# A change to a kernel

A Trainium2 kernel in raw Bass. Each change is traced through the code before it is run; then its result is given, and at the end why.

## The inputs

From the reference program:

~~~python
kernel_name = 'mk_prb_d1_jaxref_r8_336b27'
_drawn_inputs = setup_inputs
def setup_inputs(seed: int=0):
    np.random.seed(seed)
    _w = jnp.asarray
    def _L0_attn_setup():
        import jax, jax.numpy as jnp
        import numpy as np
        EPS = 1e-06
        def _rmsnorm(x, scale):
            var = jnp.mean(jnp.square(x), axis=-1, keepdims=True)
            return x * jax.lax.rsqrt(var + EPS) * scale
        key = jax.random.key(seed)
        ks = jax.random.split(key, 6)
        B, S, D, H, Dh = (2, 256, 128, 16, 64)
        x = jax.random.normal(ks[0], (B, S, D), dtype=jnp.float32)
        norm_scale = jnp.ones((D,), dtype=jnp.float32)
        wq = jax.random.normal(ks[1], (D, H, Dh), dtype=jnp.float32) / np.sqrt(D)
        wk = jax.random.normal(ks[2], (D, H, Dh), dtype=jnp.float32) / np.sqrt(D)
        wv = jax.random.normal(ks[3], (D, H, Dh), dtype=jnp.float32) / np.sqrt(D)
        w_out = jax.random.normal(ks[4], (H, Dh, D), dtype=jnp.float32) / np.sqrt(H * Dh)
        b_out = jnp.zeros((D,), dtype=jnp.float32)
        return {'x': x, 'norm_scale': norm_scale, 'wq': wq, 'wk': wk, 'wv': wv, 'w_out': w_out, 'b_out': b_out}
    _L0_attn_in = _L0_attn_setup()
    def _L0_ffn_setup():
        import jax, jax.numpy as jnp
        import numpy as np
        EMB, HID, E, TOPK = (128, 512, 8, 2)
        key = jax.random.key(seed)
        ks = jax.random.split(key, 10)
        s = 0.02
        return {'x': jax.random.normal(ks[0], (4, 256, EMB), jnp.float32), 'rw1': s * jax.random.normal(ks[1], (EMB, HID), jnp.float32), 'rb1': jnp.zeros((HID,), jnp.float32), 'rw2': s * jax.random.normal(ks[2], (HID, E), jnp.float32), 'rb2': jnp.zeros((E,), jnp.float32), 'w1': s * jax.random.normal(ks[3], (E, EMB, HID), jnp.float32), 'b1': jnp.zeros((E, HID), jnp.float32), 'w2': s * jax.random.normal(ks[4], (E, HID, EMB), jnp.float32), 'b2': jnp.zeros((E, EMB), jnp.float32)}
    _L0_ffn_in = _L0_ffn_setup()
    _d = {'L0_attn_x': _L0_attn_in['x'], 'L0_attn_norm_scale': _L0_attn_in['norm_scale'], 'L0_attn_wq': _L0_attn_in['wq'], 'L0_attn_wk': _L0_attn_in['wk'], 'L0_attn_wv': _L0_attn_in['wv'], 'L0_attn_w_out': _L0_attn_in['w_out'], 'L0_attn_b_out': _L0_attn_in['b_out'], 'L0_ffn_rw1': _L0_ffn_in['rw1'], 'L0_ffn_rb1': _L0_ffn_in['rb1'], 'L0_ffn_rw2': _L0_ffn_in['rw2'], 'L0_ffn_rb2': _L0_ffn_in['rb2'], 'L0_ffn_w1': _L0_ffn_in['w1'], 'L0_ffn_b1': _L0_ffn_in['b1'], 'L0_ffn_w2': _L0_ffn_in['w2'], 'L0_ffn_b2': _L0_ffn_in['b2']}
    _x0 = _d['L0_attn_x']
    _d['L0_attn_x'] = jax.random.normal(jax.random.fold_in(jax.random.key(seed), 1), (16, 512, 128), dtype=_x0.dtype)
    del _x0
    return _d
def setup_inputs(seed=0):
    import zlib
    import numpy as np
    out = dict(_drawn_inputs(seed))
    spreads = {'L0_attn_norm_scale': (1.0, 0.2),
     'L0_attn_b_out': (0.0, 0.1),
     'L0_ffn_rb1': (0.0, 0.277),
     'L0_ffn_rb2': (0.0, 0.1),
     'L0_ffn_b1': (0.0, 0.46),
     'L0_ffn_b2': (0.0, 0.1)}
    factors = {}
    for name, (base, spread) in spreads.items():
        noise = np.random.default_rng([zlib.crc32(name.encode()), seed]).standard_normal(out[name].shape)
        drawn = base * np.exp(spread * noise) if base else spread * noise
        out[name] = jnp.asarray(drawn.astype(out[name].dtype))
    for name, factor in factors.items():
        out[name] = (out[name] * factor).astype(out[name].dtype)
    return out
~~~

## The kernel

This version passes the check below. Parts that the changes do not touch are left out, as marked.

~~~python
from contextlib import ExitStack
import numpy as np
import concourse.bass as bass
from concourse import mybir
F32 = mybir.dt.float32
F32R = mybir.dt.float32r
ALU = mybir.AluOpType
ACT = mybir.ActivationFunctionType
AX = mybir.AxisListType
P = 128
D = 128
S = 512
H = 16
DH = 64
HP = H // 2
QT = S // P
E = 8
HID = 512
NC = HID // P
SLOTS = H * QT
LAG = 6
# ... lines 22 to 28 stand in the diff
        self.count = {}
        self.value = {}
    def add(self, engine, make, needs=(), name=None, step=1, sem=None):
        key = None
        if name is not None:
            key = sem or (engine + "_" + name[0])
            self.count[key] = self.count.get(key, 0) + step
            self.value[name] = (key, self.count[key])
        self.items[engine].append((make, [self.value[n] for n in needs if n is not None], key, step))
    def emit(self, engine, eng, sems):
        seen = {}
        for make, needs, key, step in self.items[engine]:
            for sem, value in needs:
                if seen.get(sem, 0) < value:
                    eng.wait_ge(sems[sem], value)
                    seen[sem] = value
# ... lines 45 to 51 stand in the diff
        def sb(name, shape, dt=F32):
            return ctx.enter_context(nc.sbuf_tensor(name, shape, dt))
        xin = sb("xin", [P, NX, QT, D])
        idn = sb("idn", [P, P])
        low = sb("low", [P, E * E])
        WQ = [sb("WQhi", [P, H * DH], F32R), sb("WQlo", [P, H * DH], F32R)]
        WK = [sb("WKhi", [P, H * DH], F32R), sb("WKlo", [P, H * DH], F32R)]
# ... lines 59 to 72 stand in the diff
        sqi = sb("sqi", [P, 2 * QT])
        sqo = sb("sqo", [P, 2 * QT])
        XT = [sb("XThi", [P, S], F32R), sb("XTlo", [P, S], F32R)]
        HT = [sb("HThi", [P, S], F32R), sb("HTlo", [P, S], F32R)]
        V = sb("V", [P, QT, H * DH])
        QS = sb("QS", [P, 4, S], F32R)
        KS = sb("KS", [P, 4, 2, S], F32R)
        PR = sb("PR", [P, NP, S])
# ... lines 81 to 87 stand in the diff
        RI = sb("RI", [P, 2, QT, 2])
        RX = sb("RX", [P, QT, P])
        RB = sb("RB", [P, S])
# ... lines 91 to 102 stand in the diff
        turn = {"S": 0, "T": 0}
        def ring(name, banks):
            b = banks[turn[name] % len(banks)]
            turn[name] += 1
            return b
        add = q.add
        xv = x.rearrange("(b t p) d -> b p t d", t=QT, p=P)
        ov = out.rearrange("(b t p) d -> b p t d", t=QT, p=P)
        def load(name, dst, src):
# ... lines 112 to 124 stand in the diff
        load("wq", wq_s, wq)
# ... lines 126 to 132 stand in the diff
        load("r2", R2[:].rearrange("p a b -> p (a b)"), rw2)
        load("rb2", RB2[:], rb2)
        load("rb1", RB1[:], rb1)
# ... lines 136 to 142 stand in the diff
                    stats(b, k)
            elif part == 0:
                for t in range(QT):
                    add("dve", lambda e, t=t: e.bn_stats(bn[:, t, :], xin[:, b % NX, t, :]),
                        needs=[("x", b), ("ln", b - 1, "mv") if b else None], name=("ln", b, "bn"))
            elif part == 1:
# ... lines 149 to 151 left out
            elif part == 2:
# ... lines 153 to 172 left out
        def make_rows(b, ks=(1, 0)):
            for k in ks:
                for t in range(QT):
                    add("dve", lambda e, k=k, t=t: e.tensor_scalar(
                        rows[:, k, t, :], xin[:, b % NX, t, :], mv[:, t, 0:1], sqo[:, k * QT + t:k * QT + t + 1],
                        ALU.subtract, ALU.mult),
                        needs=[("sqrt", b), ("T", b - 1, SLOTS - 1) if b else None],
                        name=("rows", b) if k == 0 else ("hrows", b))
        def turn_rows(b, k):
            bk = GB if k else MB
            for t in range(QT):
                add("pe", lambda e, t=t: e.transpose(bank[bk][:, t * P:(t + 1) * P], rows[:, k, t, :], idn[:]),
                    needs=[("hrows" if k else "rows", b), ("load", "id"), freed.get(bk)], name=("hT" if k else "xT", b))
            T = HT if k else XT
# ... lines 187 to 193 stand in the diff
                add("dve", lambda e: e.scalar_tensor_tensor(T[1][:], bank[bk][:], NS[:], T[0][:],
                                                            ALU.mult, ALU.subtract),
                    needs=[(name, b, 0)], name=(name, b, 1))
            else:
                add("dve", lambda e: e.tensor_copy(T[0][:], bank[bk][:]), needs=[("xT", b), old], name=(name, b, 0))
                add("dve", lambda e: e.tensor_tensor(T[1][:], bank[bk][:], T[0][:], ALU.subtract),
                    needs=[(name, b, 0)], name=(name, b, 1))
            freed[bk] = (name, b, 1)
# ... lines 202 to 209 left out
        def split_weights(name, src, T, n, scale=1.0, on="pool"):
            for c in range(n) if isinstance(n, int) else n:
                s = slice(c * 512, (c + 1) * 512)
                add("act", lambda e, s=s: e.mul(T[0][:, s], src[:, s], scale), needs=[("load", name)], name=("whi", name, c))
                if on == "dve":
                    add("dve", lambda e, s=s: e.scalar_tensor_tensor(
                        T[1][:, s], src[:, s], scale, T[0][:, s], ALU.mult, ALU.subtract),
                        needs=[("whi", name, c)], name=("wlo", name, c))
                    continue
                if scale != 1.0:
                    add("pool", lambda e, s=s: e.tensor_scalar(src[:, s], src[:, s], scale, None, ALU.mult),
# ... lines 221 to 229 stand in the diff
        split_weights("wk", wk_s, WK, [0], on="dve")
        split_weights("wq", wq_s, WQ, [0], DH ** -0.5, on="dve")
        turn_rows(0, 1)
        def values(b, ts=range(QT)):
            for t in ts:
                for f in range(2):
                    bk = ring("S", SR)
                    add("pe", lambda e, t=t, f=f, bk=bk: three(
                        e, bank[bk][:], halves(HT, slice(None), slice(t * P, (t + 1) * P)),
                        halves(WV, slice(None), slice(f * 512, (f + 1) * 512))),
                        needs=[("hTs", b, 1), ("wlo", "wv", f), freed.get(bk)], name=("V", b, t, f))
                    eng = "act" if f else "dve"
                    copy = (lambda e, o, i: e.copy(o, i)) if f else (lambda e, o, i: e.tensor_copy(o, i))
                    add(eng, lambda e, t=t, f=f, bk=bk, copy=copy: copy(e, V[:, t, f * 512:(f + 1) * 512], bank[bk][:]),
                        needs=[("V", b, t, f), ("PV", b - 1, HP - 1) if b else None], name=("Vs", f, b, t))
                    freed[bk] = ("Vs", f, b, t)
        def project_pair(b, p, key):
            W, name = (WK, "k") if key else (WQ, "q")
            pb = GB if key or p else MB
            add("pe", lambda e: three(e, bank[pb][:], halves(W, slice(None), slice(p * P, (p + 1) * P)),
# ... lines 250 to 259 stand in the diff
            hi = KS[own, h, 0, :] if key else QS[own, h, :]
            lo = KS[own, h, 1, :] if key else QS[other, h, :]
            return hi, lo, bank[GB if key or p else MB][own, :], own, other, h
# ... lines 263 to 277 stand in the diff
            n = b * SLOTS + i
            p, j = divmod(h, 2)
            bk = ring("S", SR)
            def make(e):
                e.matmul(bank[bk][:], QS[:, h % 4, t * P:(t + 1) * P], KS[:, h % 4, 1, :], start=True, stop=False)
                return e.matmul(bank[bk][:], QS[:, h % 4, t * P:(t + 1) * P], KS[:, h % 4, 0, :], start=False, stop=True)
            add("pe", make, needs=[("qlo", b, p, j), ("klo", b, p, j), ("kdup", b, p, j), freed.get(bk)], name=("S", b, i))
            add("dve", lambda e: e.tensor_reduce(NM[:, n % 8:n % 8 + 1], bank[bk][:], AX.X, ALU.max, negate=True),
                needs=[("S", b, i), ("exp", (n - 8) // SLOTS, (n - 8) % SLOTS) if n >= 8 else None],
                name=("max", b, i))
            freed[bk] = ("exp", b, i)
            return bk
        def probs(b, i, bk):
            h, t = divmod(i, QT)
            n = b * SLOTS + i
            need = [("max", b, i)]
            if n >= NP:
                need.append(("T", (n - NP) // SLOTS, (n - NP) % SLOTS))
            if b >= 2:
                need.append(("ri", b - 2, h // 2))
# ... lines 298 to 304 stand in the diff
                                              accum_out=RS[:, b % 2, t, h:h + 1]),
                needs=need, name=("exp", b, i))
        def turn_probs(b, i):
            h, t = divmod(i, QT)
            n = b * SLOTS + i
            bk = ring("T", TR)
            def make(e):
                for j in range(QT):
# ... lines 313 to 333 stand in the diff
                for j in range(2):
                    h = 2 * p + j
                    m = e.matmul(bank[OB][j * DH:(j + 1) * DH, :], V[:, k, h * DH:(h + 1) * DH], PT[:, h % 4, k, :],
                                 start=(k == 0), stop=(k == QT - 1))
                return m
            needs = []
            if k == 0:
                h = 2 * p + 1
                needs = [("PTd", b, h, 2), ("PTa", b, h, 3), ("Vs", 0, b, QT - 1), ("Vs", 1, b, QT - 1), freed.get(OB)]
            add("pe", make, needs=needs, name=("PV", b, p) if k == QT - 1 else None)
        def denominators(b, p):
            n = b * HP + p
            add("dve", lambda e: e.reciprocal(RI[:, n % 2], RS[:, b % 2, :, 2 * p:2 * p + 2]),
                needs=[("exp", b, 8 * p + 7), ("rx", (n - 2) // HP, (n - 2) % HP) if n >= 2 else None],
                name=("ri", b, p))
# ... lines 349 to 355 stand in the diff
                for t in range(QT):
                    m = e.transpose(bank[MB][:, t * P:(t + 1) * P], RX[:, t, :], idn[:])
# ... lines 358 to 370 stand in the diff
                if i < SLOTS:
                    if i % 8 == 0 and i // 8 + 1 < HP:
                        project_pair(b, i // 8 + 1, True)
                    if i % 8 == 1 and i // 8 + 1 < HP:
                        low_pair(b, i // 8 + 1, True)
                    if i % 8 == 6 and i // 8 + 1 < HP:
                        low_pair(b, i // 8 + 1, False)
                    if i % 8 == 5 and i // 8 + 1 < HP:
# ... lines 379 to 385 stand in the diff
                    turn_probs(b, i - LAG)
                if i < SLOTS:
                    probs(b, i, bk)
                j = i - LAG - 9
                if j >= 0 and j % 2 == 0:
                    p, k = divmod(j // 2, 4)
                    if p < HP:
# ... lines 393 to 399 left out
                if 26 <= i < 26 + 4 * 8 and i % 4 == 2 and b + 1 < NB:
                    stats(b + 1, (i - 26) // 4)
                if i == SLOTS and b + 1 < NB:
# ... lines 403 to 450 stand in the diff
                add("dve", make, needs=[*last, *more], name=("gate", b, k))
                last[0] = ("gate", b, k)
            every = [P, QT, E, E]
            l1 = LG[:].unsqueeze(2).to_broadcast(every)
            l2 = LG[:].unsqueeze(3).to_broadcast(every)
            lw = low[:].rearrange("p (a b) -> p a b", a=E).unsqueeze(1).to_broadcast(every)
            step(0, lambda e: e.tensor_copy(LG[:], bank[MB][:, 0:QT * E].rearrange("p (t e) -> p t e", t=QT)))
            freed[MB] = ("gate", b, 0)
            step(1, lambda e: e.tensor_tensor(C1, l1, l2, ALU.is_ge), ("T", b, SLOTS - 1))
            step(2, lambda e: e.tensor_tensor(C2, l1, l2, ALU.is_gt))
            step(3, lambda e: e.tensor_tensor(C1, C1, lw, ALU.mult), ("load", "low"))
# ... lines 462 to 470 left out
            m1 = gm[:, 1].unsqueeze(2).to_broadcast([P, QT, E])
            step(12, lambda e: e.tensor_tensor(gt[:, 4], LG[:], m1, ALU.subtract))
            step(13, lambda e: e.tensor_tensor(gt[:, 5], LG[:], m0, ALU.subtract))
            step(14, lambda e: e.tensor_tensor(gt[:, 6], gt[:, 4], gt[:, 5], ALU.add))
            add("act", lambda e: e.activation(gt[:, 7], gt[:, 6], ACT.Tanh, scale=0.5),
                needs=[("gate", b, 14)], name=("tanh", b))
            last[0] = ("tanh", b)
            step(15, lambda e: e.tensor_scalar(gt[:, 0], gt[:, 7], 0.5, 0.5, ALU.mult, ALU.add))
            step(16, lambda e: e.tensor_tensor(WE[:, b % 2, :, 0:E], gt[:, 0], gt[:, 1], ALU.mult))
# ... lines 480 to 567 stand in the diff
        low_pair(0, 0, False)
        preload(0, ACT.Exp)
        make_rows(0, (0,))
        split_weights("wv", wv_s, WV, 2)
        split_weights("wk", wk_s, WK, [1])
        split_weights("wq", wq_s, WQ, [1], DH ** -0.5)
        split_weights("r1", r1_s, R1, 1)
        turn_rows(0, 0)
# ... lines 576 to 591 stand in the diff
            q.emit("pe", eng, sems)
        @block.vector
        def _(eng):
# ... lines 595 to 601 left out
def arrange(a):
    f = np.ascontiguousarray
    x = a["L0_attn_x"]
    return {
        "x": f(x.reshape(-1, D)),
        "wq": f(a["L0_attn_wq"].reshape(D, H * DH)),
        "wk": f(a["L0_attn_wk"].reshape(D, H * DH)),
# ... lines 609 to 625 stand in the diff
    from concourse.bass_utils import run_bass_kernel_spmd as _run
    shape = inputs["L0_attn_x"].shape
    arrays = arrange({k: np.asarray(v) for k, v in inputs.items()})
    nc = _bacc.Bacc("TRN2", target_bir_lowering=False, num_devices=1)
    args = [nc.dram_tensor(f"in_{n}", v.shape, F32, kind="ExternalInput").ap() for n, v in arrays.items()]
    args.append(nc.dram_tensor("out_0", (shape[0] * shape[1], D), F32, kind="ExternalOutput").ap())
    block_kernel(nc, *args)
    r = _run(nc, [{f"in_{n}": v for n, v in arrays.items()}], core_ids=[0])
    return np.asarray(r.results[0]["out_0"]).reshape(shape)
~~~

## The check

Each version is built for the chip and then run in the instruction-level simulator with its race detector on. The run must end, and the outputs must be finite and agree with the reference within bounds. A version can fail by a data race, a semaphore race, a deadlock, NaN or inf, wrong values, a read of memory that it has not written, or a refusal by the build. The simulator fills memory that was never written with NaN and refuses most reads of bytes that still belong to an earlier tile.

## Change 1, to the kernel above

~~~diff
--- before.py
+++ after.py
@@ -22,7 +22,9 @@
 NP = 8
 NX = 2
 BIG = 1.0e30
-FILL = [1, 3, 5, 7, 8, 10, 11, 13]
+FILL = [1, 3, 4, 5, 7, 8, 10, 11]
+LEAD = 3
+WEIGH = [7, 10, 13, 16, 20, 24, 28]
 class Queues:
     def __init__(self):
         self.items = {"pe": [], "dve": [], "act": [], "pool": [], "sp": []}
@@ -45,7 +47,7 @@
             ins = make(eng)
             if key is not None:
                 ins.then_inc(sems[key], step)
-def block_kernel(nc, x, wq, wk, wv, wout, ns, bout, rw1, rb1, rw2, rb2, w1, b1, w2, b2, ident, lower, out):
+def block_kernel(nc, x, wq, wk, wv, wout, ns, bout, rw1, rb1, rw2, rb2, w1, b1, w2, b2, ident, lower, pick, out):
     NB = x.shape[0] // S
     q = Queues()
     with ExitStack() as ctx:
@@ -59,14 +61,17 @@
         WV = [sb("WVhi", [P, H * DH], F32R), sb("WVlo", [P, H * DH], F32R)]
         R1 = [sb("R1hi", [P, HID], F32R), sb("R1lo", [P, HID], F32R)]
         W1 = [sb("W1hi", [P, E * HID], F32R), sb("W1lo", [P, E * HID], F32R)]
-        W2 = sb("W2", [P, E, NC, D])
+        W2 = sb("W2hi", [P, E * NC * D], F32R)
+        W2L = sb("W2lo", [P, 2, NC * D], F32R)
         WO = sb("WO", [P, HP, D])
-        R2 = sb("R2", [P, NC, E])
-        RB2 = sb("RB2", [E, 1])
+        R2 = sb("R2", [P, NC, 32])
+        RB2 = sb("RB2", [P, 1])
+        PICK = sb("PICK", [P, E])
         RB1 = sb("RB1", [P, NC])
         B1 = sb("B1", [P, E * NC])
         NS = sb("NS", [P, 1])
-        BB = sb("BB", [E + 1, D])
+        BB = sb("BB", [E, D])
+        BO = sb("BO", [P, 1])
         bn = sb("bn", [P, QT, 6])
         mv = sb("mv", [P, QT, 2])
         lnt = sb("lnt", [P, 4, QT])
@@ -81,7 +86,7 @@
         rows = PR[:, 0:2].rearrange("p k (t d) -> p k t d", t=QT)
         C1 = PR[:, 2, 0:QT * E * E].rearrange("p (t a b) -> p t a b", t=QT, a=E)
         C2 = PR[:, 2, QT * E * E:2 * QT * E * E].rearrange("p (t a b) -> p t a b", t=QT, a=E)
-        LGT = PR[0:E, 3, :]
+        LG4 = PR[:, 3, :]
         NM = sb("NM", [P, 8])
         junk = sb("junk", [1, 4])
         RS = sb("RS", [P, 2, QT, H])
@@ -91,12 +96,17 @@
         PT = sb("PT", [P, 4, QT, S])
         OT = sb("OT", [P, HP, S])
         HS = PT[:, 0:2].rearrange("p a b s -> p (a b) s")
+        WEB = PT[:, 2:4].rearrange("p a b s -> p (a b) s")
+        HH = [(QS[:, 2, :], QS[:, 3, :]), (KS[:, 2, 0, :], KS[:, 2, 1, :]), (KS[:, 3, 0, :], KS[:, 3, 1, :])]
         LG = sb("LG", [P, QT, E])
-        gt = sb("gt", [P, 8, QT, E])
+        gt = PR[:, 3, 0:8 * QT * E].rearrange("p (k t e) -> p k t e", k=8, t=QT)
         gm = sb("gm", [P, 2, QT])
-        WE = sb("WE", [P, 2, QT, E + 1])
-        WET = RB[0:E + 1, :]
-        acc = sb("acc", [P, QT, D])
+        WE = sb("WE", [P, 2, QT, E])
+        WET = RB[0:E, :]
+        acc = RX
+        whole = acc[:].rearrange("p t d -> p (t d)")
+        w2_lo = nc.dram_tensor("w2_lo", (E, P, NC * D), F32, kind="Internal").ap()
+        we_rows = nc.dram_tensor("we_rows", (E, S), F32, kind="Internal").ap()
         bank = [ctx.enter_context(nc.psum_tensor(f"bank{i}", [P, 512], F32)) for i in range(8)]
         SR, TR, GB, OB, MB = [0, 1, 2], [3, 4], 5, 6, 7
         freed = {}
@@ -112,13 +122,18 @@
             add("sp", lambda e: e.dma_start(dst, src), name=("load", name), step=16, sem="load_" + name)
         def load_x(b):
             add("sp", lambda e: e.dma_start(xin[:, b % NX], xv[b]),
-                needs=[("acc", b - NX, 0, QT - 1)] if b >= NX else [],
+                needs=[("st", b - NX)] if b >= NX else [],
                 name=("x", b), step=16, sem=f"x_{b % NX}")
         wq_s = PT[:, 0, 0:2].rearrange("p a b -> p (a b)")
         wk_s = PT[:, 1, 0:2].rearrange("p a b -> p (a b)")
         wv_s = PT[:, 2, 0:2].rearrange("p a b -> p (a b)")
         r1_s = PT[:, 3, 0]
-        w1_s = W2[:].rearrange("p a b c -> p (a b c)")
+        def stage(n):
+            src = (w1 if n < E else w2)[:, n % E * 512:(n % E + 1) * 512]
+            add("sp", lambda e: e.dma_start(OT[:, 4 + n % 4, :], src), needs=[split_name(n - 4)] if n >= 4 else [],
+                name=("stage", n), step=16, sem=f"stage_{n % 4}")
+        def split_name(n):
+            return ("wlo", "w1" if n < E else "w2", n % E)
         load_x(0)
         load("id", idn[:], ident)
         load("ns", NS[:], ns)
@@ -126,7 +141,8 @@
         load("wk", wk_s, wk)
         load("wv", wv_s, wv)
         load("r1", r1_s, rw1)
-        load("w1", w1_s, w1)
+        for n in range(4):
+            stage(n)
         if NB > 1:
             load_x(1)
         load("low", low[:], lower)
@@ -136,7 +152,8 @@
         load("b1", B1[:], b1)
         load("wo", WO[:].rearrange("p a b -> p (a b)"), wout)
         load("b2", BB[0:E, :], b2)
-        load("bo", BB[E:E + 1, :], bout)
+        load("bo", BO[:], bout)
+        load("pick", PICK[:], pick)
         def stats(b, part=None):
             if part is None:
                 for k in range(8):
@@ -187,7 +204,7 @@
             name = "hTs" if k else "xTs"
             old = None
             if b:
-                old = ("S", b - 1, SLOTS - 1) if k else ("w1", b - 1, E - 1, NC - 1)
+                old = ("S", b - 1, SLOTS - 1) if k else ("w1", b - 1, E * NC - 1)
             if k:
                 add("dve", lambda e: e.tensor_scalar(T[0][:], bank[bk][:], NS[:], None, ALU.mult),
                     needs=[("hT", b), old, ("load", "ns")], name=(name, b, 0))
@@ -221,9 +238,27 @@
                         needs=[("whi", name, c)], name=("wsc", name, c))
                 add("pool", lambda e, s=s: e.tensor_tensor(T[1][:, s], src[:, s], T[0][:, s], ALU.subtract),
                     needs=[("whi", name, c), ("wsc", name, c) if scale != 1.0 else None], name=("wlo", name, c))
+        def split_chunk(n):
+            ex = n % E
+            s = slice(ex * 512, (ex + 1) * 512)
+            src = OT[:, 4 + n % 4, :]
+            hi = (W1[0] if n < E else W2)[:, s]
+            lo = W1[1][:, s] if n < E else W2L[:, ex % 2, :]
+            add("act", lambda e: e.copy(hi, src), needs=[("stage", n)], name=("whi",) + split_name(n)[1:])
+            add("pool", lambda e: e.tensor_tensor(lo, src, hi, ALU.subtract),
+                needs=[("whi",) + split_name(n)[1:], ("w2st", ex - 2) if n >= E + 2 else None], name=split_name(n))
+            if n >= E:
+                add("sp", lambda e: e.dma_start(w2_lo[ex], W2L[:, ex % 2, :].bitcast(F32)),
+                    needs=[split_name(n)], name=("w2st", ex), step=16, sem=f"w2st_{ex % 2}")
+            if n + 4 < 2 * E:
+                stage(n + 4)
+        def load_low(m):
+            if m < NB * E:
+                add("sp", lambda e: e.dma_start(W2L[:, m % 2, :].bitcast(F32), w2_lo[m % E]),
+                    needs=[("w2st", E - 2), ("w2st", E - 1), ("w2", (m - 2) // E, (m - 2) % E) if m >= 2 else None],
+                    name=("w2lo", m), step=16, sem=f"w2lo_{m % 2}")
         add("dve", lambda e: e.memset(junk[:], 0.5), name=("junk",))
         preload(0, ACT.Sqrt)
-        add("dve", lambda e: e.memset(WE[:, :, :, E:E + 1], 1.0), name=("weone",))
         stats(0)
         roots(0)
         make_rows(0, (1,))
@@ -250,10 +285,15 @@
                                       halves(HT, slice(None), slice(None))),
                 needs=[("hTs", b, 1), ("wlo", "w" + name, p // 4), freed.get(pb)], name=(name, b, p))
             n = b * HP + p
-            old = ("S", (n - 2) // HP, (n - 2) % HP * 8 + 7) if n >= 2 else None
+            old = pair_free(n)
             for j in range(2):
                 hi, lo, src, own, other, h = pair_tiles(p, key, j)
-                add("act", lambda e, hi=hi, src=src: e.copy(hi, src), needs=[(name, b, p), old], name=(name + "hi", b, p, j))
+                add("act", lambda e, hi=hi, src=src: e.copy(hi, src), needs=[(name, b, p), *old], name=(name + "hi", b, p, j))
+        def pair_free(n):
+            old = [("S", (n - 2) // HP, (n - 2) % HP * 8 + 7)] if n >= 2 else []
+            if n % HP == 1 and n > HP:
+                old.append(("w2", n // HP - 1, E - 1))
+            return old
         def pair_tiles(p, key, j):
             h = (2 * p + j) % 4
             own, other = slice(j * DH, (j + 1) * DH), slice((1 - j) * DH, (2 - j) * DH)
@@ -263,15 +303,15 @@
         def low_pair(b, p, key):
             name = "k" if key else "q"
             n = b * HP + p
-            old = ("S", (n - 2) // HP, (n - 2) % HP * 8 + 7) if n >= 2 else None
+            old = pair_free(n)
             for j in range(2):
                 hi, lo, src, own, other, h = pair_tiles(p, key, j)
                 add("dve", lambda e, hi=hi, lo=lo, src=src: e.tensor_tensor(lo, src, hi, ALU.subtract),
-                    needs=[(name + "hi", b, p, j), old], name=(name + "lo", b, p, j))
+                    needs=[(name + "hi", b, p, j), *old], name=(name + "lo", b, p, j))
                 if key:
                     add("sp", lambda e, h=h, own=own, other=other: e.dma_start(
                         KS[other, h].bitcast(F32), KS[own, h].bitcast(F32)),
-                        needs=[(name + "lo", b, p, j), old], name=("kdup", b, p, j), step=16, sem=f"kdup_{h}")
+                        needs=[(name + "lo", b, p, j), *old], name=("kdup", b, p, j), step=16, sem=f"kdup_{h}")
             freed[GB if key or p else MB] = (name + "lo", b, p, 1)
         def scores(b, i):
             h, t = divmod(i, QT)
@@ -298,7 +338,7 @@
             if b and i == 2:
                 need.append(("gate", b - 1, 5))
             if b and i == 3:
-                need.append(("lgT", b - 1))
+                need.append(("gate", b - 1, 16))
             if i < 2:
                 need.append(("xT", b))
             add("act", lambda e: e.activation(PR[:, n % NP, :], bank[bk][:], ACT.Exp, bias=NM[:, n % 8:n % 8 + 1],
@@ -313,21 +353,23 @@
                     m = e.transpose(bank[bk][:, j * P:(j + 1) * P], PR[:, n % NP, j * P:(j + 1) * P], idn[:])
                 return m
             add("pe", make, needs=[("exp", b, i), freed.get(bk)], name=("T", b, i))
-            old = None
+            old = []
             m = b * H + h - 4
             if m >= 0:
-                old = ("PV", m // H, m % H // 2)
+                old = [("PV", m // H, m % H // 2)]
             if b and h < 2:
-                old = ("w2", b - 1, E - 1)
+                old = [lo_name(b - 1, E * NC - 1), lo_name(b - 1, E * NC - 2), ("lg", b - 1)]
+            if b and h in (2, 3):
+                old = [("acc", b - 1, E - 1)]
             if b == 0 and h < 4:
-                old = ("wlo",) + (("wq", 1), ("wk", 1), ("wv", 1), ("r1", 0))[h]
+                old = [("wlo",) + (("wq", 1), ("wk", 1), ("wv", 1), ("r1", 0))[h]]
             dst = PT[:, h % 4, :, t * P:(t + 1) * P]
             src = bank[bk][:].rearrange("p (j q) -> p j q", j=QT)
             if i % 2:
-                add("act", lambda e: e.copy(dst, src), needs=[("T", b, i), old], name=("PTa", b, h, t))
+                add("act", lambda e: e.copy(dst, src), needs=[("T", b, i), *old], name=("PTa", b, h, t))
                 freed[bk] = ("PTa", b, h, t)
             else:
-                add("dve", lambda e: e.tensor_copy(dst, src), needs=[("T", b, i), old], name=("PTd", b, h, t))
+                add("dve", lambda e: e.tensor_copy(dst, src), needs=[("T", b, i), *old], name=("PTd", b, h, t))
                 freed[bk] = ("PTd", b, h, t)
         def pv(b, p, k):
             def make(e):
@@ -349,7 +391,8 @@
             add("pool", lambda e: e.tensor_copy(
                 RX[:].rearrange("p t (h e) -> p (t h) e", h=2),
                 RI[:, n % 2].rearrange("p t h -> p (t h)").unsqueeze(2).to_broadcast([P, 2 * QT, DH])),
-                needs=[("ri", b, p), ("R", (n - 1) // HP, (n - 1) % HP) if n else None], name=("rx", b, p))
+                needs=[("ri", b, p), ("R", (n - 1) // HP, (n - 1) % HP) if n else None,
+                       ("oT", b - 1) if b and p == 0 else None], name=("rx", b, p))
         def spread(b, p):
             n = b * HP + p
             def make(e):
@@ -358,13 +401,15 @@
                 return m
             prev = [("OT", (n - 1) // HP, (n - 1) % HP)] if n else []
             if b and p == 0:
-                prev.append(("OP", b - 1))
+                prev.append(("b2", b - 1))
+                prev.append(("wrow", b - 1))
             add("pe", make, needs=[("rx", b, p), freed.get(MB)], name=("R", b, p))
             add("act", lambda e: e.copy(RB[:], bank[MB][:]), needs=[("R", b, p), *prev], name=("RB", b, p))
             freed[MB] = ("RB", b, p)
         def heads_out(b, p):
             add("dve", lambda e: e.tensor_tensor(OT[:, p, :], bank[OB][:], RB[:], ALU.mult),
-                needs=[("PV", b, p), ("RB", b, p), ("OP", b - 1) if b else None], name=("OT", b, p))
+                needs=[("PV", b, p), ("RB", b, p), ("OP", b - 1) if b else None,
+                       split_name(8 + p) if b == 0 and p >= 4 else None], name=("OT", b, p))
             freed[OB] = ("OT", b, p)
         def attention(b):
             for i in range(SLOTS + LAG + 10):
@@ -379,7 +424,9 @@
                         project_pair(b, i // 8 + 1, False)
                     bk = scores(b, i)
                 if b and i in FILL:
-                    project(b - 1, *divmod(FILL.index(i), 2))
+                    project(b - 1, FILL.index(i))
+                if b and i == 14:
+                    finish(b - 1)
                 if b == 0 and i in (2, 5, 8, 11):
                     values(b, (i // 3,))
                 if 0 <= i - LAG < SLOTS:
@@ -403,48 +450,63 @@
                     roots(b + 1)
                 if i == SLOTS + 3:
                     preload(b, ACT.Silu)
-                if b == 0 and i >= 24 and i % 2 == 0 and (i - 24) // 2 < E:
-                    split_weights("w1", w1_s, W1, [(i - 24) // 2])
-                if b == 0 and i == 40:
-                    add("pool", lambda e: e.dma_start(W2[:].rearrange("p a b c -> p (a b c)"), w2),
-                        needs=[("wlo", "w1", E - 1)], name=("load", "w2"), step=16, sem="load_w2")
+                if b == 0 and i >= 2 and (i - 2) % 3 == 0 and (i - 2) // 3 < 2 * E:
+                    split_chunk((i - 2) // 3)
+                if b == 0 and i in (50, 51):
+                    load_low(i - 50)
                 if 0 <= i - SLOTS - LAG < len(tail):
                     tail[i - SLOTS - LAG](b)
         hcount = [0]
         hfree = {}
+        on_pool = lambda n: n < 4 or n % 4 == 1
+        def lo_name(b, n):
+            return ("hloP" if on_pool(n) else "hloD", b, n)
         def hidden(b, T, off, bias, k, name, wlo):
             bk = ring("S", SR)
             add("pe", lambda e: three(e, bank[bk][:], halves(T, slice(None), slice(off, off + P)),
                                       halves(XT, slice(None), slice(None))),
-                needs=[("xTs", b, 1), wlo, freed.get(bk)], name=(name, b) + k)
+                needs=[("xTs", b, 1), wlo, freed.get(bk)], name=(name, b, k))
             s = hcount[0] % 8
             hcount[0] += 1
             add("act", lambda e: e.activation(HS[:, s, :], bank[bk][:], ACT.Silu, bias=bias),
-                needs=[(name, b) + k, ("load", "rb1"), ("load", "b1"), hfree.get(s), ("PV", b, HP - 2)], name=(name + "s", b) + k)
-            freed[bk] = (name + "s", b) + k
+                needs=[(name, b, k), ("load", "rb1"), ("load", "b1"), hfree.get(s), ("PV", b, HP - 2)],
+                name=(name + "s", b, k))
+            freed[bk] = (name + "s", b, k)
             return s
         def router(b):
-            return [hidden(b, R1, c * P, RB1[:, c:c + 1], (c,), "r1", ("wlo", "r1", 0)) for c in range(NC)]
-        def expert(b, ex):
-            return [hidden(b, W1, ex * HID + c * P, B1[:, ex * NC + c:ex * NC + c + 1], (ex, c), "w1", ("wlo", "w1", ex))
-                    for c in range(NC)]
+            return [hidden(b, R1, c * P, RB1[:, c:c + 1], c, "r1", ("wlo", "r1", 0)) for c in range(NC)]
+        def expert_in(b, n):
+            if n < E * NC:
+                state["h", n] = hidden(b, W1, n * P, B1[:, n:n + 1], n, "w1", ("wlo", "w1", n // NC))
+        def expert_halves(b, n):
+            if n >= E * NC:
+                return
+            s = state["h", n]
+            m = b * E * NC + n
+            hi, lo = HH[m % 3]
+            old = ("w2c", (m - 3) // (E * NC), (m - 3) % (E * NC)) if n >= 3 else ("S", b, SLOTS - 1)
+            add("act", lambda e: e.copy(hi, HS[:, s, :]), needs=[("w1s", b, n), old], name=("hhi", b, n))
+            add("pool" if on_pool(n) else "dve", lambda e: e.tensor_tensor(lo, HS[:, s, :], hi, ALU.subtract),
+                needs=[("hhi", b, n), old], name=lo_name(b, n))
+            hfree[s] = lo_name(b, n)
         def logits(b, hs):
             def make(e):
                 for c in range(NC):
-                    m = e.matmul(bank[MB][0:E, :], R2[:, c, :], HS[:, hs[c], :], start=(c == 0), stop=(c == NC - 1))
+                    m = e.matmul(bank[MB][32 * c:32 * c + 32, :], R2[:, c, :], HS[:, hs[c], :], start=True, stop=True,
+                                 tile_position=(0, 32 * c))
                 return m
             add("pe", make, needs=[("r1s", b, NC - 1), ("load", "r2"), freed.get(MB)], name=("lg", b))
             for s in hs:
                 hfree[s] = ("lg", b)
-            add("dve", lambda e: e.tensor_scalar(LGT, bank[MB][0:E, :], RB2[:], None, ALU.add),
+            add("dve", lambda e: e.tensor_scalar(LG4, bank[MB][:], RB2[:], None, ALU.add),
                 needs=[("lg", b), ("load", "rb2"), ("T", b, SLOTS - 1)], name=("lgs", b))
             freed[MB] = ("lgs", b)
         def turn_logits(b):
             def make(e):
                 for t in range(QT):
-                    m = e.transpose(bank[MB][:, t * E:(t + 1) * E], LGT[:, t * P:(t + 1) * P], idn[0:E, 0:E])
+                    m = e.matmul(bank[MB][:, t * E:(t + 1) * E], LG4[:, t * P:(t + 1) * P], PICK[:], start=True, stop=True)
                 return m
-            add("pe", make, needs=[("lgs", b)], name=("lgT", b))
+            add("pe", make, needs=[("lgs", b), ("load", "pick"), freed.get(MB)], name=("lgT", b))
         def gates(b):
             last = [("lgT", b)]
             def step(k, make, *more):
@@ -480,88 +542,108 @@
         def turn_gates(b):
             def make(e):
                 for t in range(QT):
-                    m = e.transpose(bank[GB][0:E + 1, t * P:(t + 1) * P], WE[:, b % 2, t, :], idn[:])
+                    m = e.transpose(bank[GB][0:E, t * P:(t + 1) * P], WE[:, b % 2, t, :], idn[:])
                 return m
-            add("pe", make, needs=[("gate", b, 16), ("weone",), freed.get(GB)], name=("gT", b))
-            add("dve", lambda e: e.tensor_copy(WET[:], bank[GB][0:E + 1, :]),
+            add("pe", make, needs=[("gate", b, 16), freed.get(GB)], name=("gT", b))
+            add("dve", lambda e: e.tensor_copy(WET, bank[GB][0:E, :]),
                 needs=[("gT", b), ("OT", b, HP - 1)], name=("gTs", b))
             freed[GB] = ("gTs", b)
-        def expert_out(b, ex, hs):
-            bk = ring("T", TR)
+            add("sp", lambda e: e.dma_start(we_rows, WET),
+                needs=[("gTs", b), *[("web", b - 1, ex) for ex in range(E) if b]], name=("wrow", b), step=16, sem="wrow")
+            for ex in range(E):
+                add("sp", lambda e, ex=ex: e.dma_start(WEB[:, ex, :], we_rows[ex:ex + 1, :].to_broadcast([P, S])),
+                    needs=[("wrow", b), ("PV", b, HP - 1)], name=("web", b, ex), step=16, sem=f"web_{ex}")
+        obk = {}
+        def expert_out(b, n):
+            ex, c = divmod(n, NC)
+            m = b * E + ex
+            if c == 0:
+                obk[0] = ring("T", TR)
+            bk = obk[0]
+            hi, lo = HH[(b * E * NC + n) % 3]
+            wh, wl = W2[:, n * D:(n + 1) * D], W2L[:, m % 2, c * D:(c + 1) * D]
+            def make(e):
+                e.matmul(bank[bk][:], wh, hi, start=(c == 0), stop=False)
+                e.matmul(bank[bk][:], wl, hi, start=False, stop=False)
+                return e.matmul(bank[bk][:], wh, lo, start=False, stop=(c == NC - 1))
+            add("pe", make, needs=[lo_name(b, n), ("w2lo", m), ("whi", "w2", E - 1), freed.get(bk) if c == 0 else None],
+                name=("w2c", b, n))
+            if c < NC - 1:
+                return
+            obk[ex + 1] = bk
+            q.value[("w2", b, ex)] = q.value[("w2c", b, n)]
+            load_low(m + 2)
+        def weigh(b, ex, bk):
+            dst = whole if ex == 0 else WEB[:, ex, :]
+            add("dve", lambda e: e.tensor_tensor(dst, bank[bk][:], WEB[:, ex, :], ALU.mult),
+                needs=[("w2", b, ex), ("web", b, ex), ("R", b, HP - 1)], name=("wy", b, ex))
+            freed[bk] = ("wy", b, ex)
+            if ex:
+                add("pool", lambda e: e.tensor_tensor(whole, whole, WEB[:, ex, :], ALU.add),
+                    needs=[("wy", b, ex), ("wy", b, 0), ("acc", b, ex - 1) if ex > 1 else None], name=("acc", b, ex))
+        def gate_bias(b):
+            add("pe", lambda e: e.matmul(bank[OB][:], BB[:], WET, start=True, stop=False),
+                needs=[("OT", b, HP - 1), ("gTs", b), ("load", "b2")], name=("b2", b))
+        def project(b, p):
+            add("pe", lambda e: e.matmul(bank[OB][:], WO[:, p, :], OT[:, p, :], start=False, stop=(p == HP - 1)),
+                needs=[("OT", b, HP - 1), ("load", "wo")], name=("OP", b))
+            if p == HP - 1:
+                add("dve", lambda e: e.scalar_tensor_tensor(whole, bank[OB][:], BO[:], whole, ALU.add, ALU.add),
+                    needs=[("OP", b), ("acc", b, E - 1), ("load", "bo")], name=("part", b))
+                freed[OB] = ("part", b)
+        def finish(b):
             def make(e):
                 for t in range(QT):
-                    for c in range(NC):
-                        m = e.matmul(bank[bk][:, t * P:(t + 1) * P], HS[:, hs[c], t * P:(t + 1) * P], W2[:, ex, c, :],
-                                     start=(c == 0), stop=(c == NC - 1))
+                    m = e.transpose(bank[MB][:, t * P:(t + 1) * P], acc[:, t, :], idn[:])
                 return m
-            add("pe", make, needs=[("w1s", b, ex, NC - 1), ("load", "w2"), freed.get(bk)], name=("w2", b, ex))
-            for s in hs:
-                hfree[s] = ("w2", b, ex)
-            for t in range(QT):
-                prev = xin[:, b % NX, t, :] if ex == 0 else acc[:, t, :]
-                need = [("w2", b, ex), ("gate", b, 16)]
-                if ex == 0:
-                    need.append(("st", b - 1) if b else None)
-                else:
-                    need.append(("acc", b, ex - 1, t))
-                add("dve", lambda e, t=t, prev=prev: e.scalar_tensor_tensor(
-                    acc[:, t, :], bank[bk][:, t * P:(t + 1) * P], WE[:, b % 2, t, ex:ex + 1], prev,
-                    ALU.mult, ALU.add), needs=need, name=("acc", b, ex, t))
-            freed[bk] = ("acc", b, ex, QT - 1)
-        def project(b, t, half):
-            def make(e):
-                o = bank[OB][:, t * P:(t + 1) * P]
-                if half == 0:
-                    e.matmul(o, WET[:, t * P:(t + 1) * P], BB[:], start=True, stop=False)
-                for p in range(half * HP // 2, (half + 1) * HP // 2):
-                    m = e.matmul(o, OT[:, p, t * P:(t + 1) * P], WO[:, p, :], start=False, stop=(p == HP - 1))
-                return m
-            add("pe", make, needs=[("OT", b, HP - 1), ("gTs", b), ("load", "wo"), ("load", "b2"), ("load", "bo"),
-                                   freed.get(OB)], name=("OP", b))
-            if t == QT - 1 and half:
-                whole = acc[:].rearrange("p t d -> p (t d)")
-                add("dve", lambda e: e.tensor_tensor(whole, bank[OB][:], whole, ALU.add),
-                    needs=[("OP", b), ("acc", b, E - 1, QT - 1)], name=("sum", b))
-                freed[OB] = ("sum", b)
-                add("sp", lambda e: e.dma_start(ov[b], acc[:]),
-                    needs=[("sum", b)], name=("st", b), step=16, sem="st")
+            add("pe", make, needs=[("part", b), freed.get(MB)], name=("oT", b))
+            rows_ = xin[:, b % NX].rearrange("p t d -> p (t d)")
+            add("dve", lambda e: e.tensor_tensor(rows_, bank[MB][:], rows_, ALU.add),
+                needs=[("oT", b), ("x", b)], name=("sum", b))
+            freed[MB] = ("sum", b)
+            add("sp", lambda e: e.dma_start(ov[b], xin[:, b % NX]), needs=[("sum", b)], name=("st", b), step=16, sem="st")
+            if b + NX < NB:
+                load_x(b + NX)
         state = {}
         tail = [
             lambda b: state.__setitem__("r", router(b)),
-            lambda b: state.__setitem__(0, expert(b, 0)),
+            lambda b: [f(b, n) for n in range(LEAD) for f in (expert_in, expert_halves)],
             lambda b: None,
             lambda b: logits(b, state["r"]),
         ]
         def feed_forward(b):
             more = b + 1 < NB
-            for ex in range(E):
-                if ex + 1 < E:
-                    state[ex + 1] = expert(b, ex + 1)
-                if ex == 0:
+            for n in range(E * NC):
+                ex, c = divmod(n, NC)
+                expert_in(b, n + LEAD)
+                if n == 0:
                     turn_logits(b)
                     gates(b)
-                if ex == E - 1:
+                if n == E * NC - NC:
                     preload(b, ACT.Exp)
                     if more:
                         turn_rows(b + 1, 0)
-                expert_out(b, ex, state[ex])
-                if ex == 0 and b + NX < NB:
-                    load_x(b + NX)
-                if ex == 1:
+                if n == 3:
                     turn_gates(b)
-                    if more:
-                        make_rows(b + 1)
-                if ex == 3:
-                    if more:
-                        turn_rows(b + 1, 1)
-                if ex == 4 and more:
-                    values(b + 1, (0, 1))
+                expert_out(b, n)
+                expert_halves(b, n + LEAD)
+                if n in WEIGH:
+                    ex = WEIGH.index(n)
+                    weigh(b, ex, obk[ex + 1])
+                if n == 5 and more:
+                    make_rows(b + 1)
+                if n == 13 and more:
+                    turn_rows(b + 1, 1)
+                if n in (16, 18, 20, 22) and more:
+                    values(b + 1, (n // 2 - 8,))
+                if n == 24 and more:
                     project_pair(b + 1, 0, True)
                     low_pair(b + 1, 0, True)
-                if ex == 5 and more:
-                    values(b + 1, (2, 3))
+                if n == 26 and more:
                     project_pair(b + 1, 0, False)
                     low_pair(b + 1, 0, False)
+            weigh(b, E - 1, obk[E])
+            gate_bias(b)
         project_pair(0, 0, True)
         low_pair(0, 0, True)
         project_pair(0, 0, False)
@@ -576,16 +658,16 @@
         for b in range(NB):
             attention(b)
             feed_forward(b)
-        for t in range(QT):
-            project(NB - 1, t, 0)
-            project(NB - 1, t, 1)
+        for p in range(HP):
+            project(NB - 1, p)
+        finish(NB - 1)
         sems = {k: ctx.enter_context(nc.semaphore("s_" + k)) for k in q.count}
         block = ctx.enter_context(nc.Block())
         @block.sync
         def _(eng):
             q.emit("sp", eng, sems)
             for k, v in q.count.items():
-                if k == "st":
+                if k in ("st", "wrow") or k.startswith("w2st"):
                     eng.wait_ge(sems[k], v)
         @block.tensor
         def _(eng):
@@ -609,17 +691,18 @@
         "wv": f(a["L0_attn_wv"].reshape(D, H * DH)),
         "wout": f(a["L0_attn_w_out"].reshape(HP, P, D).transpose(1, 0, 2).reshape(P, HP * D)),
         "ns": f(a["L0_attn_norm_scale"].reshape(D, 1)),
-        "bout": f(a["L0_attn_b_out"].reshape(1, D)),
+        "bout": f(a["L0_attn_b_out"].reshape(D, 1)),
         "rw1": f(a["L0_ffn_rw1"]),
         "rb1": f(a["L0_ffn_rb1"].reshape(NC, P).T),
-        "rw2": f(a["L0_ffn_rw2"].reshape(NC, P, E).transpose(1, 0, 2).reshape(P, NC * E)),
-        "rb2": f(a["L0_ffn_rb2"].reshape(E, 1)),
+        "rw2": f(np.pad(a["L0_ffn_rw2"].reshape(NC, P, E).transpose(1, 0, 2), ((0, 0), (0, 0), (0, 32 - E))).reshape(P, NC * 32)),
+        "rb2": f(np.pad(a["L0_ffn_rb2"].reshape(E, 1), ((0, P - E), (0, 0)))),
         "w1": f(a["L0_ffn_w1"].transpose(1, 0, 2).reshape(D, E * HID)),
         "b1": f(a["L0_ffn_b1"].reshape(E * NC, P).T),
         "w2": f(a["L0_ffn_w2"].reshape(E, NC, P, D).transpose(2, 0, 1, 3).reshape(P, E * NC * D)),
         "b2": f(a["L0_ffn_b2"]),
         "ident": np.eye(P, dtype=np.float32),
         "lower": np.tile(np.tril(np.ones((E, E), np.float32), -1).reshape(1, E * E), (P, 1)),
+        "pick": np.tile(np.eye(32, E, dtype=np.float32), (4, 1)),
     }
 def kernel(**inputs):
     import concourse.bacc as _bacc
~~~

### Trace

1. Hunks in order.
- FILL changes its values; LEAD and WEIGH are new schedule constants. The signature gains `pick`.
- W2 becomes an F32R high half plus the two-slot `W2L`. R2 is padded to 32 columns; PICK and BO are new; BB loses a row.
- Aliases: LG4 and `gt` lie in PR slot 3, WEB in PT[2:4], HH in QS/KS slots 2 and 3, `acc` is RX, WET is RB[0:E]. DRAM tensors `w2_lo` and `we_rows` are new.
- `load_x` waits for `st`. `stage` goes through OT[4:8]. The `turn_rows` name changes; `split_chunk` and `load_low` are new.
- `pair_free`, the exp waits, the PT waits, the rx/RB/OT waits, the attention schedule.
- Expert, logit, gate, weighting, projection and finish code is rewritten, along with the tail waits and `arrange`.

2. Space, in bytes per partition.
- Large tensors: xin 4096, WQ/WK/WV 24576, R1 4096, W1 32768, W2 16384, W2L 4096, WO 4096, XT+HT 8192, V 16384, QS 8192, KS 16384, PR 16384, RX+RB 4096, PT 32768, OT 16384. These make 208896.
- Small ones: idn 512, low 256, R2 512, BB 512, RS 512, WE 256, B1 128, LG 128 and the rest about 460, some 3276 in all.
- The total is 212172 against about 208 KiB. About 600 bytes remain, and padding the small tensors costs roughly 120. It fits, tightly.

3. Can the new waits form a cycle? `self.value[n]` is looked up inside `add`, so every wait names an instruction already added, and each queue keeps add order. Add order is therefore a topological order. The remaining hazard is a name looked up too soon.
- rx(b,0) needs `("oT", b-1)`. `finish` is added at i=14, while pv work starts at i=15 (j = 15-6-9 = 0).
- `turn_rows(b+1,0)` at n=28 has `("w1", b, 31)`, since `expert_in(31)` comes first in that trip.
- `load_x(2)` is added at i=14 of block 1, before `stats(2)` from i=26.
- `("PV", b, 6)` exists at i=69, before the tail begins at i=70.
No missing name and no deadlock.

4. Staging in block 0. `split_chunk(n)` runs at i=2+3n, so n=15 at i=47. `stage(n+4)` waits for split n, whose Pool subtraction waits for the ACT copy, so OT slot 4+n%4 is free. `heads_out` p=4..7 waits for split 12..15, the last user of each slot. W2L slot ex%2 is rewritten only after `("w2st", ex-2)`, and each w2st semaphore has one DMA in flight. `load_low(0)` and `load_low(1)` at i=50 and 51 wait for w2st 6 and 7, which are 64 on each semaphore. All eight rows are then in DRAM. Later `load_low(m+2)` waits for w2(m), the last reader of that slot.

5. HH reuse. For n<3 the writers wait for S(b,63), the last score of pair 7, whose queries and keys filled slots 2 and 3. For n>=3 they wait for w2c(n-3), the same m%3 buffer. Pair 1 of the next block (n%8==1) waits for `("w2", b, 7)` in the ACT copy, the subtraction and the kdup DMA. Pair 0 uses slots 0 and 1. Closed.

6. HS slots against the next block's PT heads 0 and 1. The waits are hlo(31), hlo(30) and lg. With `on_pool`, 31 and 30 are both DVE; the last Pool reader is 29, which neither names. Is Pool's read of chunk 29 unordered with the PT write? The PT write also waits for T(b,i) on TensorE. That transpose stands behind w2c(29), which waited for hloP(29), and the Trainium skill's TensorE page says matmuls start and complete in program order. Ordered. Router slots are covered by lg; slot reuse inside a block goes through `hfree`, with n=4 meeting lg, which was added in the tail.

7. WEB in PT 2 and 3. The web DMAs wait for PV(b,7), and next-block heads 2 and 3 wait for acc(b-1,7), the last Pool reader. `weigh(0)` reads WEB[0] without overwriting it, and acc(1) waits for that product. `we_rows` is rewritten only after all eight earlier webs. RB is refilled only after b2 and wrow.

8. T-ring banks. Experts start at n=0,4,...,28 on two banks. Expert 2 at n=8 needs wy(0), added at n=7; expert 3 at 12 needs wy(1) from 10; expert 4 at 16 needs wy(2) from 13; then 20/16, 24/20 and 28/24. Each `freed` entry is current when `ring` returns the bank.

9. Bank OB. `gate_bias` opens with start=True over all 128 output partitions after OT(b,7). Eight OP matmuls at i=1..11 use start=False, and no other start touches OB. `part` frees it at i=11, and pv begins at i=15. The PSUM page's zero-region rule is kept. In MB, four logit matmuls each start in their own quadrant 32c. Each quadrant is cleared separately, and all 128 partitions are written before `lgs` reads the bank. `turn_logits` takes `freed.get(MB)`, which catches a later spread.

10. Do LG4 and `gt` clash? `gate` 0 waits for lgT, the reader of LG4, and later steps chain on it. The middle gate steps are left out, but the shown chain puts them after step 0. exp at i=3 of the next block waits for gate 16, after the tanh read as well. The earlier PR reader is covered by T(b,63) on `lgs`.

11. RX as accumulator. wy(0) waits for R(b,7), the last transpose of RX; rx of the next block waits for oT, which follows `part`. xin: `sum` adds in place, `st` reads it, and `load_x(b+2)` waits for `st`.

12. Values. w2 chunk n is [hid, D] as lhsT, giving [D, S]; three products carry the high and low halves. OP uses WO[:, p, :] and OT[:, p, :], also [D, S]. BO is per d, and WEB broadcasts along d. `finish` transposes each 128-token block to [token, d] and adds x. PICK sums four quadrants of eight logits, and RB2 is nonzero only in the first. WET drops the ones row because BO replaces it.

13. Operands. New Pool work touches SBUF only; DVE reads one PSUM input; DMA avoids PSUM. Mixed products use F32R on both sides. The explicit `tile_position=(0, 32 * c)` matches each output start.

14. Forecast. No printed line leaves an access unordered. The riskiest is HS chunk 29 on Pool, closed by the wait on `("T", b, i)`. What remains is the narrow SBUF margin and the build's view of the tiled logits. A pass is expected.

Verdict before the run: it passes the check (chance of passing: 82 in 100).

### Result

The version passed the check.

## Why change 1 passed

A near version failed with a data race:

~~~text
PsumBankConflict: PSUM bank conflict (core 0): Activation READ(bank7) and the earlier PE WRITE(bank7) both use PSUM bank 7, partitions 0-31, and nothing orders them: the earlier instruction is PE instruction #592 and engine Activation is only synchronized with PE instructions through #583.
Prior Instruction I-2184 :  PE Matmult out=[dt.float32@bank7_set+24:[[512, 128], [1, 8]]] in=[dt.float32@PICK_set:[[8, 128], [1, 8]], dt.float32@PR_set+1920:[[4096, 128], [1, 128]]] start_tensor_calc=True stop_tensor_calc=True tile_size=(128, 128) tile_position=(0, 0)  update:S[s_pe_lgT]++1
[cut]
~~~

From that version to this one:

~~~diff
--- before.py
+++ after.py
@@ -507,5 +507,5 @@
                     m = e.matmul(bank[MB][:, t * E:(t + 1) * E], LG4[:, t * P:(t + 1) * P], PICK[:], start=True, stop=True)
                 return m
-            add("pe", make, needs=[("lgs", b), ("load", "pick")], name=("lgT", b))
+            add("pe", make, needs=[("lgs", b), ("load", "pick"), freed.get(MB)], name=("lgT", b))
         def gates(b):
             last = [("lgT", b)]
~~~

The easiest place to break is PSUM bank 7 between the attention tail and the router. `logits` is added at i=73 and sets `freed[MB] = ("lgs", b)`. The last `pv` trip (p=7, k=3) comes only at i=77, so the last `spread` most likely follows: it writes bank 7 and leaves `freed[MB] = ("RB", b, p)` with p=7. The call that adds it is in left-out lines. `turn_logits` then writes the same bank. The wait on `("lgs", b)` is older than that spread; `freed.get(MB)` makes TensorE wait for ScalarE's `e.copy(RB[:], bank[MB][:])`.

The near version lacks only that operand. Its message names PE #592, updating `s_pe_lgT` with `PICK_set` as input, at column 24: the t=3 matmul of `turn_logits`. The unordered ScalarE read of bank 7 is likely the RB copy; the message does not name it.

The old kernel also waited on `lgs` alone. There `expert(b, 1)` put four hidden matmul groups on a three-bank ring before `turn_logits`; the fourth waited for a Silu queued after the RB copy. Now only `expert_in(b, 3)` precedes it, and its bank was freed by an earlier Silu.

The deciding rule, in the message and the Trainium skill's PSUM page: two engines on one bank and quadrant must be ordered.

On a chip. No chip run of this version is shown, and a pass in the simulator leaves that open.

The trace in hindsight. The forecast was right. Step 9 decided it: `turn_logits` takes `freed.get(MB)`, "which catches a later spread". That is the line whose absence failed the near version, though the step did not say that the old four-group lead had been lost. Recounted: 208896 + 3276 = 212172 bytes against about 208 KiB, leaving about 600; split 15 at i=47; each w2st semaphore at 64; PV(b,6) at i=69. The pass settles the doubts of step 14 about the space margin and the tiled logits, as far as build and simulator go. The roughly 120 bytes of padding in step 2 were a guess, the middle gate steps in step 10 rest on left-out lines, and so does the exact place of the last spread behind step 9.

To carry over. When a change thins out the work issued ahead of a PSUM write, check whether that work's bank waits were what ordered the write behind another engine's last read, and whether the write now waits for the bank's latest reader itself.
